# A change to a kernel

A Trainium2 kernel in Tile for eight cores. Each change is traced through the code before it is run; then its result is given, and at the end why.

## The reference

~~~python
import numpy as np
import jax
import jax.numpy as jnp
def _softmax(x, axis=-1):
    return jax.nn.softmax(x, axis=axis)
def _gelu(x):
    return jax.nn.gelu(x, approximate=True)
def _silu(x):
    return jax.nn.silu(x)
def _sigmoid(x):
    return jax.nn.sigmoid(x)
def _layernorm(x, axis=-1, eps=1e-05):
    m = jnp.mean(x, axis=axis, keepdims=True)
    v = jnp.var(x, axis=axis, keepdims=True)
    return (x - m) / jnp.sqrt(v + eps)
def _scatter_add(tgt, idx, src, axis=0):
    return tgt.at[idx].add(src)
def _segment_sum(src, seg, n):
    return jax.ops.segment_sum(src, seg, n)
kernel_name = 'mk_seq_postln_d1_jaxref_r8_5776bb'
def setup_float32(seed: int=0):
    np.random.seed(seed)
    _w = jnp.asarray
    def _L0_attn_setup():
        import jax, jax.numpy as jnp
        import numpy as np
        EMBED_DIM = 128
        VALUE_DIM = 256
        NUM_HEADS = 8
        KEY_DIM = EMBED_DIM // NUM_HEADS
        HEAD_DIM = VALUE_DIM // NUM_HEADS
        EPS = 1e-05
        B, S = (2, 256)
        def _xavier(k, shape, gain):
            a = gain * np.sqrt(6.0 / (shape[0] + shape[1]))
            return jax.random.uniform(k, shape, jnp.float32, -a, a)
        def _rel_pos(slen):
            lin = jnp.linspace(0.0, 1.0, KEY_DIM // 2)
            angle = jnp.repeat(1.0 / 10000.0 ** lin, 2)
            decay = jnp.log1p(-2.0 ** (-5.0 - jnp.arange(NUM_HEADS, dtype=jnp.float32)))
            idx = jnp.arange(slen, dtype=jnp.float32)
            sin = jnp.sin(idx[:, None] * angle[None, :])
            cos = jnp.cos(idx[:, None] * angle[None, :])
            diff = idx[:, None] - idx[None, :]
            m = jnp.where(diff[None] >= 0, jnp.exp(diff[None] * decay[:, None, None]), 0.0)
            m = m / jnp.sqrt(m.sum(-1, keepdims=True))
            return (sin, cos, m)
        def _rotate_every_two(x):
            x1 = x[..., ::2]
            x2 = x[..., 1::2]
            return jnp.stack((-x2, x1), axis=-1).reshape(x.shape)
        key = jax.random.key(0)
        ks = jax.random.split(key, 6)
        g = 2.0 ** (-2.5)
        return {'x': jax.random.normal(ks[0], (B, S, EMBED_DIM), jnp.float32), 'wq': _xavier(ks[1], (EMBED_DIM, EMBED_DIM), g), 'wk': _xavier(ks[2], (EMBED_DIM, EMBED_DIM), g), 'wv': _xavier(ks[3], (EMBED_DIM, VALUE_DIM), g), 'wg': _xavier(ks[4], (EMBED_DIM, VALUE_DIM), g), 'wo': _xavier(ks[5], (VALUE_DIM, EMBED_DIM), 1.0)}
    _L0_attn_in = _L0_attn_setup()
    def _L0_ffn_setup():
        import jax, jax.numpy as jnp
        import numpy as np
        E = 8
        H = 128
        F = 128
        K = 2
        B, T = (2, 128)
        key = jax.random.key(0)
        k1, k2, k3, k4 = jax.random.split(key, 4)
        return {'hidden_states': jax.random.normal(k1, (B, T, H), dtype=jnp.float32), 'router_weight': jax.random.normal(k2, (E, H), dtype=jnp.float32), 'gate_up_proj': jax.random.normal(k3, (E, 2 * F, H), dtype=jnp.float32), 'down_proj': jax.random.normal(k4, (E, H, F), dtype=jnp.float32)}
    _L0_ffn_in = _L0_ffn_setup()
    _d = {'L0_attn_x': _L0_attn_in['x'], 'L0_attn_wq': _L0_attn_in['wq'], 'L0_attn_wk': _L0_attn_in['wk'], 'L0_attn_wv': _L0_attn_in['wv'], 'L0_attn_wg': _L0_attn_in['wg'], 'L0_attn_wo': _L0_attn_in['wo'], 'L0_ffn_router_weight': _L0_ffn_in['router_weight'], 'L0_ffn_gate_up_proj': _L0_ffn_in['gate_up_proj'], 'L0_ffn_down_proj': _L0_ffn_in['down_proj']}
    _x0 = _d['L0_attn_x']
    _d['L0_attn_x'] = jax.random.normal(jax.random.fold_in(jax.random.key(0), 1), (8, 1024, 128), dtype=_x0.dtype)
    del _x0
    return _d
def reference_float32(L0_attn_x, L0_attn_wq, L0_attn_wk, L0_attn_wv, L0_attn_wg, L0_attn_wo, L0_ffn_router_weight, L0_ffn_gate_up_proj, L0_ffn_down_proj):
    def _L0_attn_ref(x, wq, wk, wv, wg, wo):
        import jax, jax.numpy as jnp
        import numpy as np
        EMBED_DIM = 128
        VALUE_DIM = 256
        NUM_HEADS = 8
        KEY_DIM = EMBED_DIM // NUM_HEADS
        HEAD_DIM = VALUE_DIM // NUM_HEADS
        EPS = 1e-05
        B, S = (2, 256)
        def _xavier(k, shape, gain):
            a = gain * np.sqrt(6.0 / (shape[0] + shape[1]))
            return jax.random.uniform(k, shape, jnp.float32, -a, a)
        def _rel_pos(slen):
            lin = jnp.linspace(0.0, 1.0, KEY_DIM // 2)
            angle = jnp.repeat(1.0 / 10000.0 ** lin, 2)
            decay = jnp.log1p(-2.0 ** (-5.0 - jnp.arange(NUM_HEADS, dtype=jnp.float32)))
            idx = jnp.arange(slen, dtype=jnp.float32)
            sin = jnp.sin(idx[:, None] * angle[None, :])
            cos = jnp.cos(idx[:, None] * angle[None, :])
            diff = idx[:, None] - idx[None, :]
            m = jnp.where(diff[None] >= 0, jnp.exp(diff[None] * decay[:, None, None]), 0.0)
            m = m / jnp.sqrt(m.sum(-1, keepdims=True))
            return (sin, cos, m)
        def _rotate_every_two(x):
            x1 = x[..., ::2]
            x2 = x[..., 1::2]
            return jnp.stack((-x2, x1), axis=-1).reshape(x.shape)
        b, s, _ = x.shape
        sin, cos, mask = _rel_pos(s)
        q = x @ wq
        k = x @ wk * KEY_DIM ** (-0.5)
        v = x @ wv
        g = x @ wg
        q = q.reshape(b, s, NUM_HEADS, KEY_DIM).transpose(0, 2, 1, 3)
        k = k.reshape(b, s, NUM_HEADS, KEY_DIM).transpose(0, 2, 1, 3)
        qr = q * cos + _rotate_every_two(q) * sin
        kr = k * cos + _rotate_every_two(k) * sin
        vr = v.reshape(b, s, NUM_HEADS, HEAD_DIM).transpose(0, 2, 1, 3)
        qk = jnp.einsum('bhik,bhjk->bhij', qr, kr) * mask[None]
        denom = jnp.clip(jnp.abs(jax.lax.stop_gradient(qk).sum(-1, keepdims=True)), 1.0, None)
        qk = qk / denom
        out = jnp.einsum('bhij,bhjd->bihd', qk, vr)
        out = out * jax.lax.rsqrt(jnp.mean(out * out, axis=-1, keepdims=True) + EPS)
        out = out.reshape(b, s, VALUE_DIM)
        out = jax.nn.silu(g) * out
        return out @ wo
    def _L0_ffn_ref(hidden_states, router_weight, gate_up_proj, down_proj):
        import jax, jax.numpy as jnp
        import numpy as np
        E = 8
        H = 128
        F = 128
        K = 2
        B, T = (2, 128)
        b, t, h_dim = hidden_states.shape
        h = hidden_states.reshape(-1, h_dim)
        logits = h @ router_weight.T
        probs = jax.nn.softmax(logits, axis=-1)
        top_v, top_i = jax.lax.top_k(probs, K)
        top_v = top_v / top_v.sum(axis=-1, keepdims=True)
        combine = (jax.nn.one_hot(top_i, E, dtype=top_v.dtype) * top_v[..., None]).sum(axis=1)
        combine = combine.T
        def body(acc, xs):
            gu, dp, w = xs
            gate, up = jnp.split(h @ gu.T, 2, axis=-1)
            out = jax.nn.silu(gate) * up @ dp.T
            return (acc + w[:, None] * out, None)
        acc0 = jnp.zeros_like(h)
        final, _ = jax.lax.scan(body, acc0, (gate_up_proj, down_proj, combine))
        return final.reshape(b, t, h_dim)
    x = L0_attn_x
    x = _layernorm(x + _L0_attn_ref(x, L0_attn_wq, L0_attn_wk, L0_attn_wv, L0_attn_wg, L0_attn_wo), axis=-1)
    x = _layernorm(x + _L0_ffn_ref(x, L0_ffn_router_weight, L0_ffn_gate_up_proj, L0_ffn_down_proj), axis=-1)
    return x
_drawn_inputs = setup_float32
def setup_float32(seed=0):
    import zlib
    import numpy as np
    out = dict(_drawn_inputs(seed))
    spreads = {}
    factors = {}
    for name, (base, spread) in spreads.items():
        noise = np.random.default_rng([zlib.crc32(name.encode()), seed]).standard_normal(out[name].shape)
        drawn = base * np.exp(spread * noise) if base else spread * noise
        out[name] = jnp.asarray(drawn.astype(out[name].dtype))
    for name, factor in factors.items():
        out[name] = (out[name] * factor).astype(out[name].dtype)
    return out
def setup_inputs():
    return {k: jnp.asarray(v).astype(jnp.bfloat16) for k, v in setup_float32(0).items()}
def reference(**inputs):
    out = reference_float32(**{k: v.astype(jnp.float32) for k, v in inputs.items()})
    return jax.tree.map(lambda v: v.astype(jnp.bfloat16), out)
~~~

## The kernel

This version passes the check below.

~~~python
import ml_dtypes
import numpy as np
from concourse import bass, mybir
A = mybir.AluOpType
F = mybir.ActivationFunctionType
AX = mybir.AxisListType
bf = mybir.dt.bfloat16
f32 = mybir.dt.float32
i32 = mybir.dt.int32
u32 = mybir.dt.uint32
S, D, NH, KD, HD = 1024, 128, 8, 16, 32
NC_, G, GT = 8, 4, 256
EPS = 1e-5
def input_shard_spec():
    return {"L0_attn_x": (("core_a", "core_b", "hbm"), None, None)}
def _tables():
    lin = np.linspace(0.0, 1.0, KD // 2, dtype=np.float32)
    ang = np.repeat((1.0 / np.float32(10000.0) ** lin).astype(np.float32), 2).astype(np.float64)
    pos = np.arange(S, dtype=np.float64)
    ld = np.log1p(-(2.0 ** (-5.0 - np.arange(NH, dtype=np.float64))))
    cos, sin = np.cos(pos[:, None] * ang), np.sin(pos[:, None] * ang)
    sgn = np.where(np.arange(KD) % 2 == 0, -1.0, 1.0)
    norm = np.cumsum(np.exp(pos[:, None] * ld[None, :]), axis=0)
    qs = np.exp((pos[:, None] - S / 2) * ld) / np.sqrt(norm)
    ks = np.exp(-(pos[:, None] - S / 2) * ld) * KD**-0.5
    q = np.stack([cos[:, None, :] * qs[:, :, None], (sin * sgn)[:, None, :] * qs[:, :, None]], axis=2)
    q = q.reshape(S, 2, 128).transpose(2, 1, 0)
    k = np.stack([cos[:, None, :] * ks[:, :, None], (sin * sgn)[:, None, :] * ks[:, :, None]], axis=1)
    k = k.reshape(NC_, 128, 256).transpose(1, 0, 2)
    b = ml_dtypes.bfloat16
    return np.ascontiguousarray(q).astype(b), np.ascontiguousarray(k).astype(b)
def _consts():
    b = ml_dtypes.bfloat16
    eye = np.eye(128)
    tri = (np.arange(128)[:, None] <= np.arange(128)[None, :]).astype(np.float64)
    cen = eye - 1.0 / 128
    blk = (np.arange(128)[:, None] // 32 == np.arange(4)[None, :]).astype(np.float64)
    ones = np.ones((128, 1))
    return np.concatenate([eye, tri, cen, blk, blk / 32, ones], axis=1).astype(b)
def _sel():
    s = np.zeros((8, 2, 128))
    for h in range(8):
        s[h, h // 4, (h % 4) * 32 : (h % 4) * 32 + 32] = 1
    return s.astype(ml_dtypes.bfloat16)
def kernel(tc, ins, outs):
    nc = tc.nc
    V, SC, P, T = nc.vector, nc.scalar, nc.gpsimd, nc.tensor
    x, out = ins["L0_attn_x"], outs[0]
    qnp, knp = _tables()
    qtab_d = nc.inline_tensor(qnp, name="qtab_c")
    ktab_d = nc.inline_tensor(knp, name="ktab_c")
    const_d = nc.inline_tensor(_consts(), name="misc_c")
    sel_d = nc.inline_tensor(_sel(), name="sel_c")
    iota_d = nc.inline_tensor(np.tile(np.arange(8, dtype=np.float32), (128, 1)), name="iota_c")
    with (
        tc.sbuf_pool(name="one", bufs=1) as one,
        tc.sbuf_pool(name="two", bufs=2) as two,
        tc.tile_pool(name="dr", bufs=1, space=bass.MemoryType.DRAM) as dr,
        tc.psum_pool(name="pst", bufs=1) as pst,
        tc.psum_pool(name="pa", bufs=2) as pa,
        tc.psum_pool(name="pc", bufs=2) as pc,
        tc.psum_pool(name="pq", bufs=3) as pq_,
    ):
        def ba(shape, dt, name):
            return pa.tile(shape, dt, name=name, tag="a")
        def bc(shape, dt, name):
            return pc.tile(shape, dt, name=name, tag="c")
        def bs(shape, dt, name):
            return pq_.tile(shape, dt, name=name, tag="s")
        xs = one.tile([128, NC_, 128], bf, name="xs")
        cst = one.tile([128, 393], bf, name="cst")
        sel = one.tile([8, 2, 128], bf, name="sel")
        W = one.tile([128, 512], bf, name="W")
        wg = one.tile([128, 2, 128], bf, name="wg")
        wq = one.tile([128, 128], bf, name="wq")
        qtab = one.tile([128, 2, S], bf, name="qtab")
        ktab = one.tile([128, NC_, 256], bf, name="ktab")
        gu = one.tile([128, 16, 128], bf, name="gu")
        dn = one.tile([128, 8, 128], bf, name="dn")
        wo = one.tile([128, 2, 128], bf, name="wo")
        rw = one.tile([8, 128], bf, name="rw")
        iota = one.tile([128, 8], f32, name="iota")
        xv = x[0].rearrange("(c p) d -> p c d", p=128)
        nc.sync.dma_start(out=xs[:, 0:4], in_=xv[:, 0:4])
        nc.scalar.dma_start(out=cst[:], in_=const_d[:])
        nc.scalar.dma_start(out=W[:, 0:128], in_=ins["L0_attn_wk"][:])
        nc.sync.dma_start(out=W[:, 256:512], in_=ins["L0_attn_wv"][:])
        nc.scalar.dma_start(out=wq[:], in_=ins["L0_attn_wq"][:])
        nc.sync.dma_start(out=ktab[:, 0:4], in_=ktab_d[:, 0:4])
        nc.sync.dma_start(out=qtab[:, :, 0:512], in_=qtab_d[:, :, 0:512])
        nc.sync.dma_start(out=wg[:].rearrange("p k d -> p (k d)"), in_=ins["L0_attn_wg"][:])
        nc.sync.dma_start(out=xs[:, 4:8], in_=xv[:, 4:8])
        nc.sync.dma_start(out=ktab[:, 4:8], in_=ktab_d[:, 4:8])
        nc.sync.dma_start(out=qtab[:, :, 512:1024], in_=qtab_d[:, :, 512:1024])
        nc.sync.dma_start(out=wo[:], in_=ins["L0_attn_wo"].rearrange("(k p) d -> p k d", p=128))
        nc.sync.dma_start(out=rw[:], in_=ins["L0_ffn_router_weight"][:])
        nc.sync.dma_start(out=sel[:], in_=sel_d[:])
        nc.sync.dma_start(out=iota[:], in_=iota_d[:])
        nc.sync.dma_start(out=gu[:], in_=ins["L0_ffn_gate_up_proj"].rearrange("e (u f) h -> f (e u) h", u=2))
        nc.sync.dma_start(out=dn[:], in_=ins["L0_ffn_down_proj"].rearrange("e h f -> h e f"))
        ident, tri, cen = cst[:, 0:128], cst[:, 128:256], cst[:, 256:384]
        blk4, blkm, ones = cst[:, 384:388], cst[:, 388:392], cst[:, 392:393]
        zero = one.tile([128, 512], bf, name="zero")
        V.memset(zero[:], 0.0)
        v = one.tile([128, NC_, NH, 33], bf, name="v")
        V.memset(v[:, :, :, 32:33], 1.0)
        mhalf = one.tile([128, 2], f32, name="mhalf")
        V.memset(mhalf[:], -0.5)
        Wq2 = one.tile([128, 2, 4, 2, KD], bf, name="Wq2")
        wk2 = W[:, 0:256].rearrange("p (s m two) -> p s m two", s=2, two=2)
        P.tensor_copy(wk2[:, 1, :, 0], wk2[:, 0, :, 1])
        P.tensor_copy(wk2[:, 1, :, 1], wk2[:, 0, :, 0])
        wqv = wq[:].rearrange("p (t h d) -> p t h d", t=2, h=4)
        wqs = wq[:].rearrange("p (t h m two) -> p t h m two", t=2, h=4, two=2)
        for t in range(2):
            P.tensor_copy(Wq2[:, t, :, 0], wqv[:, t])
            w2v = Wq2[:, t, :, 1].rearrange("p h (m two) -> p h m two", two=2)
            P.tensor_copy(w2v[:, :, :, 0], wqs[:, t, :, :, 1])
            P.tensor_copy(w2v[:, :, :, 1], wqs[:, t, :, :, 0])
        xT = one.tile([128, S], bf, name="xT")
        def make_xT(hf):
            p_ = ba([128, 512], bf, "p_xT")
            for c in range(4):
                T.transpose(p_[:, c * 128 : c * 128 + 128], xs[:, hf * 4 + c], ident)
            V.tensor_copy(xT[:, hf * 512 : hf * 512 + 512], p_[:])
        wo_c = one.tile([128, 2, 136], bf, name="wo_c")
        wr_lo = one.tile([128, 2, 8], bf, name="wr_lo")
        cx = one.tile([128, 136], bf, name="cx")
        rw_lo = one.tile([128, 8], bf, name="rw_lo")
        def prep_router():
            V.tensor_copy(cx[:, 0:128], cen)
            p_ = bc([128, 8], bf, "p_rw")
            T.transpose(p_[:], rw[:], ident[0:8, 0:8])
            rwT = one.tile([128, 8], bf, name="rwT")
            V.tensor_copy(rwT[:], p_[:])
            p2 = bc([128, 8], f32, "p_rwc")
            T.matmul(p2[:], lhsT=cen, rhs=rwT[:], start=True, stop=True)
            V.tensor_copy(cx[:, 128:136], p2[:])
            V.tensor_tensor(rw_lo[:], p2[:], cx[:, 128:136], A.subtract)
            pw = bc([128, 2, 128], bf, "p_woT")
            for k in range(2):
                T.transpose(pw[:, k], wo[:, k], ident)
            woT = one.tile([128, 2, 128], bf, name="woT")
            V.tensor_copy(woT[:], pw[:])
            pr = bc([128, 2, 136], f32, "p_wr")
            for k in range(2):
                T.matmul(pr[:, k], lhsT=woT[:, k], rhs=cx[:], start=True, stop=False)
                T.matmul(pr[:, k, 128:136], lhsT=woT[:, k], rhs=rw_lo[:], start=False, stop=True)
            V.tensor_copy(wo_c[:], pr[:])
            V.tensor_tensor(wr_lo[:], pr[:, :, 128:136], wo_c[:, :, 128:136], A.subtract)
        guT = one.tile([128, 16, 128], bf, name="guT")
        dnTc = one.tile([128, 8, 128], bf, name="dnTc")
        def prep_experts():
            for b in range(2):
                p_ = bs([128, 8, 128], bf, "p_ew")
                for i in range(8):
                    T.transpose(p_[:, i], gu[:, b * 8 + i], ident)
                V.tensor_copy(guT[:, b * 8 : b * 8 + 8], p_[:])
            for b in range(2):
                p_ = bs([128, 4, 128], f32, "p_ed")
                for i in range(4):
                    T.matmul(p_[:, i], lhsT=dn[:, b * 4 + i], rhs=cen, start=True, stop=True)
                SC.copy(dnTc[:, b * 4 : b * 4 + 4], p_[:])
        Q2 = one.tile([128, 2, S], bf, name="Q2")
        K2 = one.tile([128, 2, S], bf, name="K2")
        kr = one.tile([128, NC_, NH, 2, KD], bf, name="kr")
        sgT = one.tile([128, 2, S], bf, name="sgT")
        def project(g):
            gs = slice(g * GT, g * GT + GT)
            pks = []
            for cc in range(2):
                c = 2 * g + cc
                p1 = ba([128, 512], f32, "p_kv")
                T.matmul(p1[:], lhsT=xT[:, c * 128 : c * 128 + 128], rhs=W[:], start=True, stop=True)
                pp = two.tile([128, 2, 128], bf, name="kprod")
                V.tensor_tensor(pp[:].rearrange("p s d -> p (s d)"), p1[:, 0:256], ktab[:, c], A.mult)
                SC.copy(v[:, c, :, 0:32], p1[:, 256:512].rearrange("p (h d) -> p h d", h=NH))
                a0, a1 = (
                    pp[:, s].rearrange("p (h d) -> p h d", h=NH).unsqueeze(2).to_broadcast([128, NH, 2, KD]) for s in range(2)
                )
                P.tensor_tensor(kr[:, c], a0, a1, A.add)
            pq = ba([128, 2, GT], f32, "p_q")
            for t in range(2):
                T.matmul(pq[:, t], lhsT=Wq2[:, t].rearrange("p h s d -> p (h s d)"), rhs=xT[:, gs], start=True, stop=True)
            V.tensor_tensor(Q2[:, :, gs], pq[:], qtab[:, :, gs], A.mult)
            p2 = ba([128, 2, GT], f32, "p_g")
            for t in range(2):
                T.matmul(p2[:, t], lhsT=wg[:, t], rhs=xT[:, gs], start=True, stop=True)
            SC.activation(sgT[:, :, gs], p2[:], F.Silu)
            pk = ba([128, 2, 2, 128], bf, "p_kT")
            for cc in range(2):
                for t in range(2):
                    T.transpose(pk[:, t, cc], kr[:, 2 * g + cc, 4 * t : 4 * t + 4].rearrange("p h s d -> p (h s d)"), ident)
            SC.copy(K2[:, :, gs].rearrange("p t (c j) -> p t c j", c=2), pk[:])
        st = pst.tile([128, 2, 33], f32, name="st")
        stb = [one.tile([128, 2, 33], bf, name=f"stb{i}") for i in range(2)]
        kb = [one.tile([128, 2, 4], bf, name=f"kb{i}") for i in range(2)]
        def scores(g):
            sm = []
            for r in range(4):
                rows = slice(32 * r, 32 * r + 32)
                s_ = bs([128, 2, 2, 128], f32, f"p_s{r}")
                for cc in range(2):
                    sl = slice((2 * g + cc) * 128, (2 * g + cc) * 128 + 128)
                    for t in range(2):
                        T.matmul(
                            s_[:, cc, t], lhsT=K2[rows, t, sl], rhs=Q2[rows, t, sl], start=True, stop=True, tile_position=(32 * r, 0)
                        )
                m_ = two.tile([128, 2, 2, 128], bf, name=f"sm{r}")
                sm.append(m_)
                mv, sv = (a[:].rearrange("p c t i -> p (c t) i") for a in (m_, s_))
                if r < 2:
                    V.tensor_tensor(mv, sv, tri.unsqueeze(1).to_broadcast([128, 4, 128]), A.mult)
                else:
                    SC.copy(mv, sv)
                    P.affine_select(
                        mv, mv, pattern=[[0, 4], [1, 128]], compare_op=A.is_ge, fill=0.0, base=0, channel_multiplier=-1
                    )
            av = ba([128, 2, GT], f32, "p_av")
            stat = bc([128, 2, 2, NH], f32, "p_stat")
            T.matmul(av[:].rearrange("p t i -> p (t i)"), lhsT=ident, rhs=zero[:], start=True, stop=True)
            T.matmul(stat[:].rearrange("p c k h -> p (c k h)"), lhsT=ident, rhs=zero[:, 0:32], start=True, stop=False)
            for cc in range(2):
                c = 2 * g + cc
                sl = slice(c * 128, c * 128 + 128)
                ol = slice(cc * 128, cc * 128 + 128)
                if c < NC_ - 1:
                    if c == 0:
                        T.matmul(st[:].rearrange("p t d -> p (t d)"), lhsT=ident, rhs=zero[:, 0:66], start=True, stop=True)
                    for t in range(2):
                        for r in range(4):
                            T.matmul(
                                st[32 * r : 32 * r + 32, t],
                                lhsT=kr[:, c, 4 * t + r].rearrange("p s d -> p (s d)"),
                                rhs=v[:, c, 4 * t + r],
                                start=False,
                                stop=True,
                                skip_group_check=True,
                                tile_position=(0, 32 * r),
                            )
                    V.tensor_copy(stb[(c + 1) % 2][:], st[:])
                    V.tensor_tensor(
                        kb[(c + 1) % 2][:],
                        st[:, :, 32:33].to_broadcast([128, 2, 4]),
                        blk4.unsqueeze(1).to_broadcast([128, 2, 4]),
                        A.mult,
                    )
                for t in range(2):
                    if c > 0:
                        for r in range(4):
                            rows = slice(32 * r, 32 * r + 32)
                            T.matmul(
                                av[rows, t, ol],
                                lhsT=stb[c % 2][rows, t, 0:32],
                                rhs=Q2[rows, t, sl],
                                start=False,
                                stop=False,
                                tile_position=(32 * r, 32 * r),
                                skip_group_check=True,
                            )
                        T.matmul(stat[:, cc, 0, 4 * t : 4 * t + 4], lhsT=Q2[:, t, sl], rhs=kb[c % 2][:, t], start=False, stop=False)
                    for r in range(4):
                        h = 4 * t + r
                        T.matmul(
                            av[32 * r : 32 * r + 32, t, ol],
                            lhsT=v[:, c, h, 0:32],
                            rhs=sm[r][:, cc, t],
                            start=False,
                            stop=True,
                            tile_position=(0, 32 * r),
                            skip_group_check=True,
                        )
                        T.matmul(stat[:, cc, 0, h : h + 1], lhsT=sm[r][:, cc, t], rhs=ones, start=False, stop=False)
            gs = slice(g * GT, g * GT + GT)
            sq = two.tile([128, 2, GT], bf, name="sq")
            SC.activation(sq[:], av[:], F.Square)
            g1 = two.tile([128, 2, GT], bf, name="g1")
            V.tensor_tensor(g1[:], av[:], sgT[:, :, gs], A.mult)
            for cc in range(2):
                for t in range(2):
                    T.matmul(
                        stat[:, cc, 1, 4 * t : 4 * t + 4],
                        lhsT=sq[:, t, cc * 128 : cc * 128 + 128],
                        rhs=blkm,
                        start=False,
                        stop=(cc == 1 and t == 1),
                    )
            return stat, g1
        def attend(g, stat, g1):
            a = two.tile([128, 2, NH], f32, name="den")
            SC.activation(a[:], stat[:, :, 0], F.Square, scale=EPS**0.5)
            tt = two.tile([128, 2, NH], f32, name="tt")
            V.scalar_tensor_tensor(tt[:], a[:], EPS, stat[:, :, 1], A.max, A.add)
            rb_ = two.tile([128, 2, NH], bf, name="rmsr")
            rsqrt(tt[:], [128, 2, NH], rb_[:])
            pr = bc([8, 2, 128], bf, "p_rT")
            for cc in range(2):
                T.transpose(pr[:, cc], rb_[:, cc], ident)
            rT = two.tile([8, 2, 128], bf, name="rT")
            V.tensor_copy(rT[:], pr[:])
            pb_ = bc([128, 2, GT], f32, "p_rb")
            for t in range(2):
                T.matmul(pb_[:, t], lhsT=sel[:, t], rhs=rT[:].rearrange("e c t -> e (c t)"), start=True, stop=True)
            gT = two.tile([128, 2, GT], bf, name="gT")
            V.tensor_tensor(gT[:], g1[:], pb_[:], A.mult)
            pz = bc([128, 2, 136], f32, "p_z")
            for cc in range(2):
                c = 2 * g + cc
                lx = xT[:, c * 128 : c * 128 + 128]
                z = pz[:, cc]
                T.matmul(z, lhsT=lx, rhs=cx[:], start=True, stop=False)
                T.matmul(z[:, 128:136], lhsT=lx, rhs=rw_lo[:], start=False, stop=False)
                for k in range(2):
                    lg = gT[:, k, cc * 128 : cc * 128 + 128]
                    T.matmul(z, lhsT=lg, rhs=wo_c[:, k], start=False, stop=False)
                    T.matmul(z[:, 128:136], lhsT=lg, rhs=wr_lo[:, k], start=False, stop=(k == 1))
            ssz = two.tile([128, 2], f32, name="ssz")
            junk = two.tile([128, 128], bf, name="junk")
            for cc in range(2):
                SC.activation(junk[:], pz[:, cc, 0:128], F.Square, accum_out=ssz[:, cc : cc + 1])
            m8 = two.tile([128, 2, 8], f32, name="m8")
            x8 = two.tile([128, 2, 8], u32, name="x8")
            L = two.tile([128, 2, 8], f32, name="L")
            V.tensor_copy(L[:], pz[:, :, 128:136])
            for cc in range(2):
                V.max(m8[:, cc], L[:, cc])
            for cc in range(2):
                V.max_index(x8[:, cc], m8[:, cc], L[:, cc])
            xf = two.tile([128, 2, 2], f32, name="xf")
            V.tensor_copy(xf[:], x8[:, :, 0:2])
            d = two.tile([128, 2], f32, name="d")
            V.tensor_tensor(d[:], m8[:, :, 0], m8[:, :, 1], A.subtract)
            rstd = ln_rstd(ssz)
            h = two.tile([128, 2, 128], bf, name="h")
            for cc in range(2):
                SC.activation(h[:, cc], pz[:, cc, 0:128], F.Copy, scale=rstd[:, cc : cc + 1])
            eq = two.tile([128, 4, 8], f32, name="eq")
            V.tensor_tensor(
                eq[:],
                iota[:].unsqueeze(1).to_broadcast([128, 4, 8]),
                xf[:].rearrange("p c q -> p (c q)").unsqueeze(2).to_broadcast([128, 4, 8]),
                A.is_equal,
            )
            P.tensor_tensor(d[:], d[:], rstd[:], A.mult)
            th = two.tile([128, 2], f32, name="th")
            SC.activation(th[:], d[:], F.Tanh, scale=0.5)
            wv = two.tile([128, 2, 2], f32, name="wv")
            P.tensor_scalar(wv[:, :, 0], th[:], 0.5, 0.5, A.mult, A.add)
            P.tensor_scalar(wv[:, :, 1], th[:], -0.5, 0.5, A.mult, A.add)
            wt = two.tile([128, 2, 2, 8], f32, name="wt")
            P.tensor_tensor(
                wt[:].rearrange("p c q e -> p (c q) e"),
                eq[:],
                wv[:].rearrange("p c q -> p (c q)").unsqueeze(2).to_broadcast([128, 4, 8]),
                A.mult,
            )
            wc = two.tile([128, 2, 8], bf, name="wc")
            P.tensor_tensor(wc[:], wt[:, :, 0], wt[:, :, 1], A.add)
            ph = bc([128, 2, 128], bf, "p_hT")
            for cc in range(2):
                T.transpose(ph[:, cc], h[:, cc], ident)
            V.tensor_copy(hT[:, g * GT : g * GT + GT].rearrange("p (c t) -> p c t", c=2), ph[:])
            pw = bc([8, 2, 128], bf, "p_wT")
            for cc in range(2):
                T.transpose(pw[:, cc], wc[:, cc], ident)
            wT = two.tile([8, 2, 128], bf, name="wT")
            V.tensor_copy(wT[:], pw[:])
            nc.sync.dma_start(out=wdr[g], in_=wT[:].rearrange("e c t -> e (c t)"))
            nc.sync.dma_start(
                out=wbc[g][:],
                in_=wdr[g].rearrange("e t -> (e t)").unsqueeze(0).to_broadcast([128, 8 * GT]),
            )
        def rsqrt(t, shape, dst):
            y = two.tile(shape, f32, name="rs_y")
            a = two.tile(shape, f32, name="rs_a")
            V.tensor_scalar(y[:].bitcast(i32), t.bitcast(i32), -0.5, float(0x5F3759DF), A.mult, A.add)
            for it in range(2):
                V.scalar_tensor_tensor(a[:], y[:], -0.5, t, A.mult, A.mult)
                V.tensor_tensor(a[:], a[:], y[:], A.mult)
                V.scalar_tensor_tensor(dst if it == 1 else y[:], a[:], 1.5, y[:], A.add, A.mult)
        def ln_rstd(ss):
            t = two.tile([128, 2], f32, name="ln_t")
            P.tensor_scalar(t[:], ss[:], 1.0 / D, EPS, A.mult, A.add)
            r = two.tile([128, 2], f32, name="ln_r")
            P.tensor_tensor(r[:], t[:], mhalf[:], A.pow)
            return r
        hT = one.tile([128, S], bf, name="hT")
        wdr = [dr.tile([8, GT], bf, name=f"wdr{g}") for g in range(G)]
        wbc = [one.tile([128, 8 * GT], bf, name=f"wbc{g}") for g in range(G)]
        mine = [one.tile([128, 2, 128], bf, name=f"mine{g}") for g in range(G)]
        recv = [one.tile([128, 8, 256], bf, name=f"recv{g}") for g in range(G)]
        def moe(g):
            hs = hT[:, g * GT : g * GT + GT]
            act = two.tile([128, 8, GT], bf, name="act")
            for e2 in range(4):
                pg_ = bs([128, 2, GT], f32, "p_gate")
                for j in range(2):
                    T.matmul(pg_[:, j], lhsT=guT[:, 4 * e2 + 2 * j], rhs=hs, start=True, stop=True)
                pu = bs([128, 2, GT], f32, "p_up")
                for j in range(2):
                    T.matmul(pu[:, j], lhsT=guT[:, 4 * e2 + 2 * j + 1], rhs=hs, start=True, stop=True)
                sl_ = two.tile([128, 2, GT], bf, name="silu")
                SC.activation(sl_[:], pg_[:], F.Silu)
                t_ = two.tile([128, 2, GT], bf, name="tmul")
                V.tensor_tensor(t_[:], sl_[:], pu[:], A.mult)
                (P if e2 == 0 else V).tensor_tensor(
                    act[:, 2 * e2 : 2 * e2 + 2],
                    t_[:],
                    wbc[g][:].rearrange("p (e t) -> p e t", e=8)[:, 2 * e2 : 2 * e2 + 2],
                    A.mult,
                )
            py = ba([128, 2, 128], f32, "p_y")
            T.matmul(py[:].rearrange("p k d -> p (k d)"), lhsT=ident, rhs=zero[:, 0:256], start=True, stop=False)
            for k in range(2):
                T.matmul(py[:, k], lhsT=hs[:, k::2], rhs=cen, start=False, stop=False)
            for e in (2, 3, 4, 5, 6, 7, 0, 1):
                for k in range(2):
                    T.matmul(py[:, k], lhsT=act[:, e, k::2], rhs=dnTc[:, e], start=False, stop=(e == 1 and k == 1))
            ssy = two.tile([128, 2], f32, name="ssy")
            junk = two.tile([128, 128], bf, name="junk")
            for k in range(2):
                SC.activation(junk[:], py[:, k], F.Square, accum_out=ssy[:, k : k + 1])
            r = ln_rstd(ssy)
            V.tensor_scalar(mine[g][:, 0], py[:, 0], r[:, 0:1], None, A.mult)
            SC.activation(mine[g][:, 1], py[:, 1], F.Copy, scale=r[:, 1:2])
        ov = out.rearrange("r (g p k) d -> g p r (k d)", g=G, p=128, k=2)
        with tc.collective(replica_groups=[list(range(8))], shared_outs=[r[:] for r in recv], sems=G) as cc:
            def finish(g):
                moe(g)
                cc.remote_dma_broadcast_einops(
                    recv[g][:], mine[g][:].rearrange("p k d -> p (k d)"), remote_sem=cc.sems[g], repeat="R p f -> S p R f"
                )
                cc.wait_inc(cc.sems[g], 16, acquire=[recv[g][:]])
                nc.sync.dma_start(out=ov[g], in_=recv[g][:])
            make_xT(0)
            project(0)
            project(1)
            make_xT(1)
            prep_router()
            s0 = scores(0)
            s1 = scores(1)
            attend(0, *s0)
            project(2)
            prep_experts()
            project(3)
            s2 = scores(2)
            attend(1, *s1)
            finish(0)
            s3 = scores(3)
            attend(2, *s2)
            finish(1)
            attend(3, *s3)
            finish(2)
            finish(3)
~~~

## The check

Each version is built for the chip and then run in the instruction-level simulator with its race detector on. The run must end, and the outputs must be finite and agree with the reference within bounds. A version can fail by a data race, a semaphore race, a deadlock, NaN or inf, wrong values, a read of memory that it has not written, or a refusal by the build. The simulator fills memory that was never written with NaN and refuses most reads of bytes that still belong to an earlier tile. Tile gives a tile its slot at its first write; tiles of one tag take their slots in the order in which the code first writes them, while other ready work may be reordered; a deadlock over slots is found when the kernel is built.

## Change 1, to the kernel above

~~~diff
--- before.py
+++ after.py
@@ -222,8 +222,6 @@
             T.matmul(stat[:].rearrange("p c k h -> p (c k h)"), lhsT=ident, rhs=zero[:, 0:32], start=True, stop=False)
             for cc in range(2):
                 c = 2 * g + cc
-                sl = slice(c * 128, c * 128 + 128)
-                ol = slice(cc * 128, cc * 128 + 128)
                 if c < NC_ - 1:
                     if c == 0:
                         T.matmul(st[:].rearrange("p t d -> p (t d)"), lhsT=ident, rhs=zero[:, 0:66], start=True, stop=True)
@@ -245,8 +243,10 @@
                         blk4.unsqueeze(1).to_broadcast([128, 2, 4]),
                         A.mult,
                     )
-                for t in range(2):
-                    if c > 0:
+            cs = [(cc, 2 * g + cc, slice((2 * g + cc) * 128, (2 * g + cc) * 128 + 128), slice(cc * 128, cc * 128 + 128)) for cc in range(2)]
+            for cc, c, sl, ol in cs:
+                if c > 0:
+                    for t in range(2):
                         for r in range(4):
                             rows = slice(32 * r, 32 * r + 32)
                             T.matmul(
@@ -258,18 +258,24 @@
                                 tile_position=(32 * r, 32 * r),
                                 skip_group_check=True,
                             )
-                        T.matmul(stat[:, cc, 0, 4 * t : 4 * t + 4], lhsT=Q2[:, t, sl], rhs=kb[c % 2][:, t], start=False, stop=False)
+            for cc, c, sl, ol in cs:
+                for t in range(2):
                     for r in range(4):
-                        h = 4 * t + r
                         T.matmul(
                             av[32 * r : 32 * r + 32, t, ol],
-                            lhsT=v[:, c, h, 0:32],
+                            lhsT=v[:, c, 4 * t + r, 0:32],
                             rhs=sm[r][:, cc, t],
                             start=False,
                             stop=True,
                             tile_position=(0, 32 * r),
                             skip_group_check=True,
                         )
+            for cc, c, sl, ol in cs:
+                for t in range(2):
+                    if c > 0:
+                        T.matmul(stat[:, cc, 0, 4 * t : 4 * t + 4], lhsT=Q2[:, t, sl], rhs=kb[c % 2][:, t], start=False, stop=False)
+                    for r in range(4):
+                        h = 4 * t + r
                         T.matmul(stat[:, cc, 0, h : h + 1], lhsT=sm[r][:, cc, t], rhs=ones, start=False, stop=False)
             gs = slice(g * GT, g * GT + GT)
             sq = two.tile([128, 2, GT], bf, name="sq")
~~~

### Trace

1. The diff, hunk by hunk.
   - Hunk 1 removes `sl` and `ol` from the first `for cc in range(2)` loop, which keeps the `st` matmuls and the writes of `stb` and `kb`.
   - Hunk 2 ends that loop after the `kb` write, builds `cs` as (cc, c, sl, ol), and opens a second loop for the cross-chunk `av` matmuls reading `stb[c % 2]`.
   - Hunk 3 makes a third loop for the intra-chunk `av` matmuls and a fourth for all `stat[:, cc, 0, ...]` matmuls, reading `kb[c % 2]` and `sm[r]`. No tile, tag, shape or semaphore is new.

2. Names and slices. For g=1, `cs` gives (0, 2, 256:384, 0:128) and (1, 3, 384:512, 128:256), equal to the old `sl` and `ol`. The state loop indexes `kr[:, c, ...]` and `v[:, c, ...]` and needs neither slice. Every name is bound before use, and the operands are those of the old calls.

3. Is accumulation in `av` and `stat` still sound? `av` is opened by `rhs=zero[:]` with `start=True`, covering all 512 columns and all quadrants, so zeros are stored and bits set. All later writes have `start=False` and add. `stat` is opened with 32 zero columns and later writes add; its closing `stop` remains on the `blkm` matmul. The Trainium skill's PSUM page says a matmul without `first_mm` adds where the bit is set, so regrouping these additions changes at most fp32 rounding.

4. Can two row tiles meet in one bank and quadrant? The second loop uses tile (32r, 32r), so row tile r writes only quadrant r of `av`. The third loop uses (0, 32r) with K=128, which takes every row group. The last matmul of the second loop, r=3, writes quadrant 3; the next writes quadrant 0. When quadrant 3 is reached again, K=128 matmuls through all row groups stand between. No new pairing of concurrent row tiles appears here.

5. Does `stb` still hold the right state at its moved read? The writer is `V.tensor_copy(stb[(c + 1) % 2][:], st[:])`, where `st` is the running sum over chunks 0..c. The reader for chunk c takes `stb[c % 2]` and needs chunks 0..c-1. Only two buffers exist, by parity.
   - g=0: c=0 writes `stb[1]` (chunk 0); c=1 writes `stb[0]` (0..1). Then c=0 skips its read, and c=1 reads `stb[1]`, chunk 0. Right.
   - g=1: on entry `stb[0]` holds 0..1. c=2 writes `stb[1]` (0..2); c=3 writes `stb[0]` (0..3). Only then does c=2 read `stb[0]`, getting 0..3 where 0..1 is required. c=3 reads `stb[1]`, 0..2, right.
   - g=2: c=4 writes `stb[1]` (0..4), c=5 writes `stb[0]` (0..5); c=4 then reads 0..5 instead of 0..3.
   - g=3: c=6 writes `stb[1]` (0..6); c=7 fails `c < NC_ - 1`, so `stb[0]` keeps 0..5, and c=6 reads it correctly.

   Chunks 2 and 4 therefore read an overwritten state.

6. Does `kb` follow the same path? `kb[(c + 1) % 2]` is written beside `stb`, and the fourth loop reads `kb[c % 2]`. At c=2 it carries the key sums of 0..3, at c=4 of 0..5. The denominator is wrong for the same rows.

7. Is this an unordered access instead? The tiles are named persistent tiles, and Tile derives dependencies from the traced order, so the read at c=2 waits for the copy at c=3. The old value is lost in program order on every schedule. The same edges run forward only: `st`, then the copies, then the reads. No cycle forms, and no slot is taken in a new tag order.

8. Size and finiteness. Chunk 2 now adds chunk 2's whole unmasked contribution on top of the masked one, plus chunk 3. For head 0 the decay log is about -0.0317, so a key up to 255 positions ahead gets a weight near exp(8), roughly 3000. Future tokens dominate many rows. Squares of that remain finite in fp32, and `a` with `A.max` by `EPS` keeps `tt` positive. The per-head RMS scaling removes magnitude, not direction, so the attention output for 256 of 1024 rows per core changes substantially, and router choices follow.

9. Weighing. Races, slot cycles and illegal operands have no support in steps 2 to 7. The overwritten parity buffers are certain on every schedule and yield finite values. The expected end is a completed run whose chunks 2 and 4 disagree with the reference well past rounding.

Verdict before the run: it gives wrong values (chance of passing: 3 in 100).

### Result

The version gave wrong values.

~~~text
AssertionError: relative error 1.037813e-01 > 2e-2
assert 0.1037812523991977 < 0.02
~~~

## Trying a fix

Steps 5 and 6 found this fault: the overwritten `stb` and `kb` buffers of chunks 2 and 4 account for the relative error 1.037813e-01 against 2e-2. A repair that retains the regrouped loops must keep states c, c+1 and c+2 alive together; three buffers indexed modulo 3 do so.

~~~diff
--- before.py
+++ after.py
@@ -194,6 +194,6 @@
             SC.copy(K2[:, :, gs].rearrange("p t (c j) -> p t c j", c=2), pk[:])
         st = pst.tile([128, 2, 33], f32, name="st")
-        stb = [one.tile([128, 2, 33], bf, name=f"stb{i}") for i in range(2)]
-        kb = [one.tile([128, 2, 4], bf, name=f"kb{i}") for i in range(2)]
+        stb = [one.tile([128, 2, 33], bf, name=f"stb{i}") for i in range(3)]
+        kb = [one.tile([128, 2, 4], bf, name=f"kb{i}") for i in range(3)]
         def scores(g):
             sm = []
@@ -237,7 +237,7 @@
                                 tile_position=(0, 32 * r),
                             )
-                    V.tensor_copy(stb[(c + 1) % 2][:], st[:])
+                    V.tensor_copy(stb[(c + 1) % 3][:], st[:])
                     V.tensor_tensor(
-                        kb[(c + 1) % 2][:],
+                        kb[(c + 1) % 3][:],
                         st[:, :, 32:33].to_broadcast([128, 2, 4]),
                         blk4.unsqueeze(1).to_broadcast([128, 2, 4]),
@@ -252,5 +252,5 @@
                             T.matmul(
                                 av[rows, t, ol],
-                                lhsT=stb[c % 2][rows, t, 0:32],
+                                lhsT=stb[c % 3][rows, t, 0:32],
                                 rhs=Q2[rows, t, sl],
                                 start=False,
@@ -274,5 +274,5 @@
                 for t in range(2):
                     if c > 0:
-                        T.matmul(stat[:, cc, 0, 4 * t : 4 * t + 4], lhsT=Q2[:, t, sl], rhs=kb[c % 2][:, t], start=False, stop=False)
+                        T.matmul(stat[:, cc, 0, 4 * t : 4 * t + 4], lhsT=Q2[:, t, sl], rhs=kb[c % 3][:, t], start=False, stop=False)
                     for r in range(4):
                         h = 4 * t + r
~~~

In group g the writes go to indices 2g+1 and 2g+2 modulo 3, so index 2g survives until its reads. The next group overwrites it only after those reads in program order. The two extra SBUF tiles hold 132 and 16 bytes of data per partition, a small addition. PSUM slots and tags are unchanged. The remaining risk is a second fault in the regrouped matmuls that the wrong values hid, which the code does not suggest. Chance of passing: 95 in 100.

The patched version passed the check.

The run confirms that three buffers modulo 3 remove the wrong values while all the regrouped loops stay; it was not run on a chip. The patch cures the fault. It gives up none of the change, only two more small SBUF tiles. `stb` and `kb` were mended in one run, so neither was tested alone. The printed code shows no other place with this parity slip.

## Why change 1 failed

The rule comes from the code: a read gets the last value written to that tile in traced order. The old loop read at c before c+1 overwrote that parity, which is why two buffers were enough. Chunk 6 escapes, because `c < NC_ - 1` stops c=7 from writing. A chip would be harmed too, since the wrong value is fixed by program order and not by timing.

The trace in hindsight. Step 5 decided it by running the parity indices for all four groups, and step 6 carried the same overwrite to `kb`. The result agrees with steps 8 and 9 in that the error is finite and about five times the bound; it does not measure the weights that step 8 estimates. It bears out step 7's point that the reads are ordered, in that the message reports values and no race. The patched version keeps the split loops, so the regrouped accumulation and the row-tile order of steps 3 and 4 pass in the simulator; those tile pairings on a chip are not run.

To carry over. When one loop is split so that the writes of buffers reused in turn come before the reads, count how many values are live between the loops and compare that with the number of buffers, for each trip.
